# Completion counting for the query and key part stores in the projection stage

A Trainium2 kernel in raw Bass, reviewed for correctness before it was run.

## The reference

~~~python
import numpy as np
import jax
import jax.numpy as jnp
def _softmax(x, axis=-1):
    return jax.nn.softmax(x, axis=axis)
def _gelu(x):
    return jax.nn.gelu(x, approximate=True)
def _silu(x):
    return jax.nn.silu(x)
def _sigmoid(x):
    return jax.nn.sigmoid(x)
def _layernorm(x, axis=-1, eps=1e-05):
    m = jnp.mean(x, axis=axis, keepdims=True)
    v = jnp.var(x, axis=axis, keepdims=True)
    return (x - m) / jnp.sqrt(v + eps)
def _scatter_add(tgt, idx, src, axis=0):
    return tgt.at[idx].add(src)
def _segment_sum(src, seg, n):
    return jax.ops.segment_sum(src, seg, n)
kernel_name = 'mk_lm_tower_d1_tok_ids1024_r4_4f51e9'
def setup_inputs(seed: int=0):
    np.random.seed(seed)
    _w = jnp.asarray
    def _rec_inputs():
        import jax
        import jax.numpy as jnp
        _rk = jax.random.key(seed)
        x = jax.random.randint(jax.random.fold_in(_rk, 1), (8, 256), 0, 200, jnp.int32)
        return x
    x = _rec_inputs()
    def _L0_tok_setup():
        import jax, jax.numpy as jnp
        import numpy as np
        NUM_LEVELS = 32
        SCALE = 0.15
        OPEN_TOKENS = jnp.array([40, 91, 123], dtype=jnp.int32)
        CLOSE_TOKENS = jnp.array([41, 93, 125], dtype=jnp.int32)
        def _compute_levels(token_ids, num_levels):
            is_open = (token_ids[..., None] == OPEN_TOKENS).any(-1)
            is_close = (token_ids[..., None] == CLOSE_TOKENS).any(-1)
            delta = is_open.astype(jnp.int32) - is_close.astype(jnp.int32)
            def step(lvl, d):
                lvl = jnp.clip(lvl + d, 0, num_levels - 1)
                return (lvl, lvl)
            init = jnp.zeros(token_ids.shape[0], dtype=jnp.int32)
            _, levels = jax.lax.scan(step, init, delta.T)
            return levels.T
        key = jax.random.key(seed)
        k1, k2 = jax.random.split(key)
        token_ids = jax.random.randint(k1, (8, 2048), 0, 200, dtype=jnp.int32)
        level_emb = jax.random.normal(k2, (NUM_LEVELS, 256), dtype=jnp.float32)
        return {'token_ids': token_ids, 'level_emb': level_emb}
    _L0_tok_all = _L0_tok_setup()
    _L0_tok_in = {k: v for k, v in _L0_tok_all.items() if k in ('level_emb',)}
    del _L0_tok_all
    def _L0_attn_setup():
        import jax, jax.numpy as jnp
        import numpy as np
        import math
        D_MODEL = 256
        NUM_HEADS = 16
        D_K = D_MODEL // NUM_HEADS
        MAX_LEN = 512
        B, S = (2, 256)
        key = jax.random.key(seed)
        ks = jax.random.split(key, 10)
        lin_scale = 1.0 / math.sqrt(D_MODEL)
        Wq = jax.random.uniform(ks[0], (D_MODEL, D_MODEL), jnp.float32, -lin_scale, lin_scale)
        Wk = jax.random.uniform(ks[1], (D_MODEL, D_MODEL), jnp.float32, -lin_scale, lin_scale)
        Wv = jax.random.uniform(ks[2], (D_MODEL, D_MODEL), jnp.float32, -lin_scale, lin_scale)
        Wo = jax.random.uniform(ks[3], (D_MODEL, D_MODEL), jnp.float32, -lin_scale, lin_scale)
        bq = jnp.zeros((D_MODEL,), jnp.float32)
        bk = jnp.zeros((D_MODEL,), jnp.float32)
        bv = jnp.zeros((D_MODEL,), jnp.float32)
        bo = jnp.zeros((D_MODEL,), jnp.float32)
        er_bound = math.sqrt(6.0 / (MAX_LEN + D_K))
        Er = jax.random.uniform(ks[4], (MAX_LEN, D_K), jnp.float32, -er_bound, er_bound)
        x = jax.random.normal(ks[5], (B, S, D_MODEL), jnp.float32)
        return {'x': x, 'Wq': Wq, 'bq': bq, 'Wk': Wk, 'bk': bk, 'Wv': Wv, 'bv': bv, 'Wo': Wo, 'bo': bo, 'Er': Er}
    _L0_attn_all = _L0_attn_setup()
    _L0_attn_in = {k: v for k, v in _L0_attn_all.items() if k in ('Wq', 'bq', 'Wk', 'bk', 'Wv', 'bv', 'Wo', 'bo', 'Er')}
    del _L0_attn_all
    def _L0_ffn_setup():
        import jax, jax.numpy as jnp
        import numpy as np
        D_MODEL = 256
        N_HEADS = 16
        D_HEAD = D_MODEL // N_HEADS
        N_EXPERTS = 8
        TOP_K = 2
        D_FF = 512
        EPS = 1e-06
        def rmsnorm(x, w):
            return x * jax.lax.rsqrt(jnp.mean(x * x, axis=-1, keepdims=True) + EPS) * w
        def swiglu(x, w_gate, w_up, w_down):
            return jax.nn.silu(x @ w_gate) * (x @ w_up) @ w_down
        key = jax.random.key(seed)
        ks = jax.random.split(key, 16)
        s = 0.02
        B, S = (2, 512)
        return {'X': jax.random.normal(ks[0], (B, S, D_MODEL), dtype=jnp.float32), 'norm1_w': jnp.ones((D_MODEL,), jnp.float32), 'norm2_w': jnp.ones((D_MODEL,), jnp.float32), 'wq': jax.random.normal(ks[1], (D_MODEL, D_MODEL), jnp.float32) * s, 'wk': jax.random.normal(ks[2], (D_MODEL, D_MODEL), jnp.float32) * s, 'wv': jax.random.normal(ks[3], (D_MODEL, D_MODEL), jnp.float32) * s, 'wo': jax.random.normal(ks[4], (D_MODEL, D_MODEL), jnp.float32) * s, 'router_w': jax.random.normal(ks[5], (D_MODEL, N_EXPERTS), jnp.float32) * s, 'sh_gate': jax.random.normal(ks[6], (D_MODEL, D_FF), jnp.float32) * s, 'sh_up': jax.random.normal(ks[7], (D_MODEL, D_FF), jnp.float32) * s, 'sh_down': jax.random.normal(ks[8], (D_FF, D_MODEL), jnp.float32) * s, 'e_gate': jax.random.normal(ks[9], (N_EXPERTS, D_MODEL, D_FF), jnp.float32) * s, 'e_up': jax.random.normal(ks[10], (N_EXPERTS, D_MODEL, D_FF), jnp.float32) * s, 'e_down': jax.random.normal(ks[11], (N_EXPERTS, D_FF, D_MODEL), jnp.float32) * s}
    _L0_ffn_all = _L0_ffn_setup()
    _L0_ffn_in = {k: v for k, v in _L0_ffn_all.items() if k in ('norm1_w', 'norm2_w', 'wq', 'wk', 'wv', 'wo', 'router_w', 'sh_gate', 'sh_up', 'sh_down', 'e_gate', 'e_up', 'e_down')}
    del _L0_ffn_all
    return {'x': x, 'L0_tok_level_emb': _L0_tok_in['level_emb'], 'L0_attn_Wq': _L0_attn_in['Wq'], 'L0_attn_bq': _L0_attn_in['bq'], 'L0_attn_Wk': _L0_attn_in['Wk'], 'L0_attn_bk': _L0_attn_in['bk'], 'L0_attn_Wv': _L0_attn_in['Wv'], 'L0_attn_bv': _L0_attn_in['bv'], 'L0_attn_Wo': _L0_attn_in['Wo'], 'L0_attn_bo': _L0_attn_in['bo'], 'L0_attn_Er': _L0_attn_in['Er'], 'L0_ffn_norm1_w': _L0_ffn_in['norm1_w'], 'L0_ffn_norm2_w': _L0_ffn_in['norm2_w'], 'L0_ffn_wq': _L0_ffn_in['wq'], 'L0_ffn_wk': _L0_ffn_in['wk'], 'L0_ffn_wv': _L0_ffn_in['wv'], 'L0_ffn_wo': _L0_ffn_in['wo'], 'L0_ffn_router_w': _L0_ffn_in['router_w'], 'L0_ffn_sh_gate': _L0_ffn_in['sh_gate'], 'L0_ffn_sh_up': _L0_ffn_in['sh_up'], 'L0_ffn_sh_down': _L0_ffn_in['sh_down'], 'L0_ffn_e_gate': _L0_ffn_in['e_gate'], 'L0_ffn_e_up': _L0_ffn_in['e_up'], 'L0_ffn_e_down': _L0_ffn_in['e_down']}
def reference(x, L0_tok_level_emb, L0_attn_Wq, L0_attn_bq, L0_attn_Wk, L0_attn_bk, L0_attn_Wv, L0_attn_bv, L0_attn_Wo, L0_attn_bo, L0_attn_Er, L0_ffn_norm1_w, L0_ffn_norm2_w, L0_ffn_wq, L0_ffn_wk, L0_ffn_wv, L0_ffn_wo, L0_ffn_router_w, L0_ffn_sh_gate, L0_ffn_sh_up, L0_ffn_sh_down, L0_ffn_e_gate, L0_ffn_e_up, L0_ffn_e_down):
    import jax
    import jax.numpy as jnp
    def _L0_tok_ref(token_ids, level_emb):
        import jax, jax.numpy as jnp
        import numpy as np
        NUM_LEVELS = 32
        SCALE = 0.15
        OPEN_TOKENS = jnp.array([40, 91, 123], dtype=jnp.int32)
        CLOSE_TOKENS = jnp.array([41, 93, 125], dtype=jnp.int32)
        def _compute_levels(token_ids, num_levels):
            is_open = (token_ids[..., None] == OPEN_TOKENS).any(-1)
            is_close = (token_ids[..., None] == CLOSE_TOKENS).any(-1)
            delta = is_open.astype(jnp.int32) - is_close.astype(jnp.int32)
            def step(lvl, d):
                lvl = jnp.clip(lvl + d, 0, num_levels - 1)
                return (lvl, lvl)
            init = jnp.zeros(token_ids.shape[0], dtype=jnp.int32)
            _, levels = jax.lax.scan(step, init, delta.T)
            return levels.T
        levels = _compute_levels(token_ids, NUM_LEVELS)
        hierarchy_pos = level_emb[levels]
        return hierarchy_pos * SCALE
    def _L0_attn_ref(x, Wq, bq, Wk, bk, Wv, bv, Wo, bo, Er):
        import jax, jax.numpy as jnp
        import numpy as np
        import math
        D_MODEL = 256
        NUM_HEADS = 16
        D_K = D_MODEL // NUM_HEADS
        MAX_LEN = 512
        B, S = (2, 256)
        Bsz, Slen, Dm = x.shape
        H, dk = (NUM_HEADS, D_K)
        def proj(W, b):
            y = jnp.einsum('bsd,ed->bse', x, W) + b
            return y.reshape(Bsz, Slen, H, dk).transpose(0, 2, 1, 3)
        Q = proj(Wq, bq)
        K = proj(Wk, bk)
        V = proj(Wv, bv)
        AC = jnp.einsum('bhid,bhjd->bhij', Q, K)
        rel_pos = jnp.arange(Slen - 1, -Slen, -1)
        idx = rel_pos + (Slen - 1)
        Er_emb = Er[idx]
        BD_full = jnp.einsum('bhid,md->bhim', Q, Er_emb)
        i_idx = jnp.arange(Slen)[:, None]
        m_idx = Slen - 1 - i_idx + jnp.arange(Slen)[None, :]
        BD = BD_full[:, :, i_idx, m_idx]
        scores = (AC + BD) / math.sqrt(dk)
        attn = jax.nn.softmax(scores, axis=-1)
        out = jnp.einsum('bhij,bhjd->bhid', attn, V)
        out = out.transpose(0, 2, 1, 3).reshape(Bsz, Slen, Dm)
        return jnp.einsum('bsd,ed->bse', out, Wo) + bo
    def _L0_ffn_ref(X, norm1_w, norm2_w, wq, wk, wv, wo, router_w, sh_gate, sh_up, sh_down, e_gate, e_up, e_down):
        import jax, jax.numpy as jnp
        import numpy as np
        D_MODEL = 256
        N_HEADS = 16
        D_HEAD = D_MODEL // N_HEADS
        N_EXPERTS = 8
        TOP_K = 2
        D_FF = 512
        EPS = 1e-06
        def rmsnorm(x, w):
            return x * jax.lax.rsqrt(jnp.mean(x * x, axis=-1, keepdims=True) + EPS) * w
        def swiglu(x, w_gate, w_up, w_down):
            return jax.nn.silu(x @ w_gate) * (x @ w_up) @ w_down
        B, S, d = X.shape
        scale = 1.0 / jnp.sqrt(jnp.asarray(D_HEAD, X.dtype))
        h = rmsnorm(X, norm1_w)
        q = (h @ wq).reshape(B, S, N_HEADS, D_HEAD)
        k = (h @ wk).reshape(B, S, N_HEADS, D_HEAD)
        v = (h @ wv).reshape(B, S, N_HEADS, D_HEAD)
        scores = jnp.einsum('bshd,bthd->bhst', q, k) * scale
        attn = jax.nn.softmax(scores, axis=-1)
        ctx = jnp.einsum('bhst,bthd->bshd', attn, v).reshape(B, S, d)
        X = X + ctx @ wo
        h2 = rmsnorm(X, norm2_w).reshape(B * S, d)
        logits = h2 @ router_w
        probs = jax.nn.softmax(logits, axis=-1)
        topw, topi = jax.lax.top_k(probs, TOP_K)
        topw = jax.nn.softmax(topw, axis=-1)
        combine = jnp.sum(jax.nn.one_hot(topi, N_EXPERTS, dtype=h2.dtype) * topw[..., None], axis=1)
        shared = swiglu(h2, sh_gate, sh_up, sh_down)
        gate = jnp.einsum('td,edf->etf', h2, e_gate)
        up = jnp.einsum('td,edf->etf', h2, e_up)
        eout = jnp.einsum('etf,efd->etd', jax.nn.silu(gate) * up, e_down)
        spec = jnp.einsum('etd,te->td', eout, combine)
        moe_out = (shared + spec).reshape(B, S, d)
        return X + moe_out
    h = _L0_tok_ref(x, L0_tok_level_emb)
    h = h + _L0_attn_ref(_layernorm(h, axis=-1), L0_attn_Wq, L0_attn_bq, L0_attn_Wk, L0_attn_bk, L0_attn_Wv, L0_attn_bv, L0_attn_Wo, L0_attn_bo, L0_attn_Er)
    h = h + _L0_ffn_ref(_layernorm(h, axis=-1), L0_ffn_norm1_w, L0_ffn_norm2_w, L0_ffn_wq, L0_ffn_wk, L0_ffn_wv, L0_ffn_wo, L0_ffn_router_w, L0_ffn_sh_gate, L0_ffn_sh_up, L0_ffn_sh_down, L0_ffn_e_gate, L0_ffn_e_up, L0_ffn_e_down)
    return h
_drawn_inputs = setup_inputs
def setup_inputs(seed=0):
    import zlib
    import numpy as np
    out = dict(_drawn_inputs(seed))
    spreads = {'L0_attn_bq': (0.0, 0.329),
     'L0_attn_bk': (0.0, 2.0),
     'L0_attn_bv': (0.0, 0.1),
     'L0_attn_bo': (0.0, 0.1),
     'L0_ffn_norm1_w': (1.0, 0.6),
     'L0_ffn_norm2_w': (1.0, 0.6)}
    factors = {'L0_attn_Er': 8.0,
     'L0_ffn_wq': 8.0,
     'L0_ffn_wk': 8.0,
     'L0_ffn_router_w': 4.582,
     'L0_ffn_e_gate': 3.769,
     'L0_ffn_e_up': 3.645,
     'L0_ffn_e_down': 3.78,
     'L0_ffn_sh_gate': 2.856,
     'L0_ffn_sh_down': 2.745}
    for name, (base, spread) in spreads.items():
        noise = np.random.default_rng([zlib.crc32(name.encode()), seed]).standard_normal(out[name].shape)
        drawn = base * np.exp(spread * noise) if base else spread * noise
        out[name] = jnp.asarray(drawn.astype(out[name].dtype))
    for name, factor in factors.items():
        out[name] = (out[name] * factor).astype(out[name].dtype)
    return out
~~~

## The kernel before

This version failed with a semaphore race:

~~~text
SemaphoreRace: Activation (I-2505) waits for semaphore $161 pj_moved >= 96, which can be met by SP (I-2184) (incremented it to 80), SP (I-2186) (incremented it to 96) and also by SP (I-2188) (incremented it to 112), SP (I-2190) (incremented it to 128): on hardware the wait may pass after either.
~~~

Parts that the change does not touch are left out, as marked.

~~~python
import concourse.bass as bass
from concourse import mybir
from contextlib import ExitStack
F32 = mybir.dt.float32
F32R = mybir.dt.float32r
BF16 = mybir.dt.bfloat16
I32 = mybir.dt.int32
U32 = mybir.dt.uint32
ALU = mybir.AluOpType
ACT = mybir.ActivationFunctionType
AX = mybir.AxisListType
B, S, D = 8, 256, 256
T = B * S
H, DK = 16, 16
L = 32
E, F = 8, 512
P = 128
NT = T // P
DC = D // P
FC = F // P
QK_SCALE = 1.0 / DK ** 0.5
EMB_SCALE = 0.15
LN_EPS, RMS_EPS = 1e-5, 1e-6
LEFT = (0, 1, 2, 0, 1, 0)
RIGHT = (0, 0, 0, 1, 1, 2)
SLOTS = len(LEFT)
KP = SLOTS * DK
L3 = 3 * L
BP = 2
NPAIR = B // BP
QI = 16
STEPS = P // QI
COLS = BP * H * QI
PADV = 32
RB = 3
ARENA = 4 * H * S
QK_WORDS = RB * H * S
SLOTS_X = (2 * T + E * (P - 1)) // P
NG = H // 4
PAY = 4
DX = D + PAY
# ... lines 42 to 47 left out
class Chain:
    def __init__(self, eng, sem):
        self.eng, self.sem, self.base, self.k, self.trip, self.per = eng, sem, 0, 0, None, 0
    def enter(self, trip, per):
        self.base, self.k, self.trip, self.per = self.base + self.k, 0, trip, per
# ... lines 53 to 55 left out
    def __call__(self, ins, apart=None):
        ins.then_inc(self.sem, 1)
        self.k += 1
        done = self.base + self.k
        self.eng.wait_ge(self.sem, done if self.trip is None else self.trip * self.per + done)
        if apart is not None:
            self.eng.sem_inc(apart)
def build_program(nc, a, outs):
    ctx = ExitStack()
    with ctx:
        def sem(name):
            return ctx.enter_context(nc.semaphore(name))
        def kept(name, shape, dt):
            return ctx.enter_context(nc.sbuf_tensor(name, shape, dt))
        g = Shared()
        g.sem = sem
        g.ps = ctx.enter_context(nc.psum_tensor("ps", [P, 8, 512], F32))
        g.identF = kept("identF", [P, P], F32)
        g.identB = kept("identB", [P, P], BF16)
        g.negIB = kept("negIB", [P, P], BF16)
        g.xs = nc.dram_tensor("expert_in", [SLOTS_X * P, DX], F32, kind="Internal").ap()
        g.qd = nc.dram_tensor("qk_parts", [2, B, 3, D, S], BF16, kind="Internal").ap()
# ... lines 78 to 85 left out
        g.SD = kept("SD", [P, FC, D], F32)
        g.s_sw, g.s_zd = sem("shared_w"), sem("zeroed")
        g.s_ld = [sem("fa_load" + n) for n in names(RB)]
        with ExitStack() as mid:
            g.A = mid.enter_context(nc.sbuf_tensor("arena", [P, ARENA], F32))
            g.QK = g.A[0:KP + 1, 0:QK_WORDS].bitcast(BF16).rearrange("p (r k h t) -> p r k h t", r=RB, k=2, h=H)
            g.OT = mid.enter_context(nc.sbuf_tensor("OT", [P, NT, NG, P], F32))
            with ExitStack() as low:
                def lo(name, shape, dt):
                    return low.enter_context(nc.sbuf_tensor(name, shape, dt))
# ... lines 96 to 114 left out
def tables(nc, g, a):
    sem, ps = g.sem, g.ps
    s_in = [sem("in_" + n) for n in ("tok", "tab", "w", "er", "id", "wo", "bias", "dump")]
    s_dve, s_act, s_pool = sem("tab_dve"), sem("tab_act"), sem("tab_pool")
    s_lv, s_lvp, s_ln, s_xt, s_xtc, s_proj, s_sp, s_qkT, s_qkTc, s_ac, s_er, s_erT, s_idb, s_rs, s_zero = (
        sem("tab_" + n) for n in "levels levelsB norm xT xTc proj split qkT qkTc ac er erT idb rstd zero".split())
    with ExitStack() as c:
        def sb(n, sh, dt):
            return c.enter_context(nc.sbuf_tensor("t_" + n, sh, dt))
# ... lines 124 to 129 left out
        W = g.A[:, 0:3 * DC * D].rearrange("p (n c d) -> p n c d", n=3, c=DC)
        zfill = g.SG[:].rearrange("p c f -> p (c f)")[:, 0:3 * DX]
        dump = sb("dump", [P, 3], F32)
        bias, tab, r1, r2 = (g.A[0:L, (6 + 3 * k) * D:(9 + 3 * k) * D].rearrange("p (n d) -> p n d", n=3) for k in range(4))
        parts = [sb("part" + i, [L, 3, D], BF16) for i in names(3)]
        KT = sb("KT", [L, H, KP], BF16)
        qkT = sb("qkT", [KP, 2, H, L], BF16)
        er, e1, e2 = sb("er", [P, 4, DK], F32), sb("e1", [P, 4, DK], F32), sb("e2", [P, 4, DK], F32)
        eparts = [sb("epart" + i, [P, 4, DK], BF16) for i in names(3)]
        EP = sb("EP", [P, 4, SLOTS, DK], BF16)
# ... lines 140 to 143 left out
        with nc.Block() as block:
            @block.sync
            def _(sp):
# ... lines 147 to 154 left out
                sp.wait_ge(s_zero, 1)
                sp.dma_start(g.xs.rearrange("(n p r) d -> p n (r d)", r=3, p=P), zfill.unsqueeze(1).to_broadcast([P, SLOTS_X // 3, 3 * DX])
                             ).then_inc(g.s_zd, 16)
                sp.wait_ge(s_in[5], 16)
# ... lines 159 to 174 left out
            def _(pool):
                G = nc.gpsimd
# ... lines 177 to 195 left out
            def _(dve):
                do = Chain(dve, s_dve)
                V = nc.vector
# ... lines 199 to 223 left out
                for n in range(3):
                    dve.wait_ge(s_proj, n + 1)
                    do(V.tensor_tensor(tab[:, n], ps[0:L, 5 + n, 0:D], bias[:, n], ALU.add))
                split(V, do, tab[:], r1[:], r2[:], [x[:] for x in parts])
                heads = [[x[:, n].rearrange("p (h d) -> p h d", h=H) for x in parts] for n in range(2)]
                for n in range(SLOTS):
                    at = slice(n * DK, (n + 1) * DK)
# ... lines 231 to 240 left out
                for n in range(3):
                    do(V.tensor_copy(g.V3[n * L:(n + 1) * L], parts[n][:, 2]))
            @block.tensor
            def _(pe):
# ... lines 245 to 275 left out
def level_attention(nc, g):
    sem, ps = g.sem, g.ps
    (s_evac, s_mx, s_tr, s_m, s_qp, s_qb, s_ap, s_ab, s_vp, s_vs, s_pv, s_ot, s_ms, s_apart) = (
        sem("la_" + n) for n in ("evac halfmax turned max q_made q_kept a_made a_kept "
                                 "v_made v_kept pv out init apart").split())
    s_built, s_ready, s_exp = ([sem("la_" + n + k) for k in names(2)] for n in ("built", "ready", "exp"))
    NS = 2 * STEPS
    UN = H // 2
    FIRST = ((6, 7), (2, 3))
    with ExitStack() as c:
        def sb(n, sh, dt):
            return c.enter_context(nc.sbuf_tensor("la_" + n, sh, dt))
        def flat(x, pattern):
            return x[:].rearrange(pattern)
        QB = flat(g.V2, "p t h d -> p (t h d)").bitcast(BF16)[0:KP].rearrange("p (f b h i) -> p f b h i", f=2, b=BP, h=H)
        AQ = flat(g.XS, "p t d -> p (t d)")[:, 0:NT * D].bitcast(BF16)[0:L3].rearrange("p (f b h i) -> p f b h i", f=2, b=BP, h=H)
        rows = flat(g.HS, "p t d -> p (t d)")
        VW = BP * 2 * H * PADV
        Vs = rows[:, 0:VW].rearrange("p (b j h d) -> p b j h d", b=BP, j=2, h=H)
        SA, SM = (rows[:, VW + k * COLS:VW + (k + 1) * COLS].bitcast(BF16).rearrange("p (n c) -> p n c", n=2) for k in range(2))
        m = sb("m", [P, 2, 4], BF16)
        PT = g.A[:].rearrange("p (f j h i) -> p f j h i", f=2, j=2, h=BP * H)
        OHq = g.OH3[0:L].rearrange("p (q b f i) -> p q b f i", b=BP, f=2, i=P)
        XT = ps[:, 4].bitcast(BF16)[:, 0:512]
        with nc.Block() as block:
# ... lines 301 to 306 left out
            def _(pe):
                mm = nc.tensor.matmul
                def make_unit(pair, half, u, made, banks=(6, 7), kept=None):
                    kept = made + 1 if kept is None else kept
                    pe.wait_ge(s_qb, kept)
                    pe.sem_inc(s_apart)
                    rhs = OHq[:, bass.ds(pair, 1), :, half, :]
                    for k in range(2):
                        last = mm(ps[0:KP, banks[0], k * BP * P:(k + 1) * BP * P], g.QT[:, 2 * u + k], rhs, start=True, stop=True)
# ... lines 316 to 321 left out
                def build(pair, n, jh):
# ... lines 323 to 327 left out
                    for b in range(BP):
                        mm(bank[:, b * H * QI:(b + 1) * H * QI], g.OH3[:, bass.ds(pair * (BP * S) + (n // NS * BP + b) * S + jh * P, P)],
                           AQ[:, half, b, :, q0:q0 + QI], start=b == 0, stop=False, skip_group_check=True)
                    cols = bank.rearrange("p (h i) -> p h i", i=QI)
# ... lines 332 to 349 left out
                def make_values(pair, b):
                    pe.wait_ge(s_vs, pair * BP + b + 1)
                    pe.wait_ge(s_ot, pair * 4 + 1)
                    for jh in range(2):
                        last = mm(ps[:, 5, jh * D:(jh + 1) * D], g.OH3[:, bass.ds(pair * (BP * S) + b * S + jh * P, P)], g.V3[:],
                                  start=True, stop=True)
                    last.then_inc(s_vp, 1)
# ... lines 357 to 426 left out
                            act.wait_ge(s_ready[jh], pair * NS + n + 1)
                            nc.scalar.activation(PT[:, half, jh, :, k * QI:(k + 1) * QI],
                                                 ps[:, 2 * (n % 2) + jh].rearrange("p (h i) -> p h i", i=QI),
                                                 ACT.Exp, scale=QK_SCALE).then_inc(s_exp[jh], 1)
                        if k < UN - 1:
                            keep_unit(1 - half, k + 1, pair * (2 * UN) + UN + half * UN + k + 2)
            @block.vector
            def _(dve):
                def keep_unit(half, u, made, bank=6):
                    dve.wait_ge(s_qp, made)
                    nc.vector.tensor_copy(QB[:, half, :, 2 * u:2 * u + 2], ps[0:KP, bank].rearrange("p (h b i) -> p b h i", h=2, b=BP)
                                          ).then_inc(s_qb, 1)
                def keep_out(pair, half, b):
                    dve.wait_ge(s_pv, pair * 4 + half * 2 + b + 1)
                    nc.vector.tensor_copy(g.OT[:, bass.ds(pair * 4 + b * 2 + half, 1)], ps[:, 5].rearrange("p (o g i) -> p o g i", o=1, g=NG)
                                          ).then_inc(s_ot, 1)
                nc.vector.memset(QB[0:1, 0, 0, 0, 0:1], 0.0).then_inc(s_qb, 1)
                nc.vector.memset(g.OT[0:1, 0, 0, 0:1], 0.0).then_inc(s_ot, 1)
                dve.wait_ge(s_qb, 1)
                dve.wait_ge(s_ot, 1)
                for u in range(UN):
                    keep_unit(0, u, u + 1, FIRST[u % 2][0])
                def halves_max(pair, n):
                    dve.wait_ge(s_built[1], pair * NS + n + 1)
                    dve.wait_ge(s_evac, pair * NS + n + 1)
                    nc.vector.tensor_tensor(SM[:, n % 2], ps[:, 2 * (n % 2) + 1], SA[:, n % 2], ALU.max).then_inc(s_mx, 1)
                halves_max(0, 0)
                with dve.Fori(0, NPAIR) as pair:
                    for n in range(NS):
                        half, k = divmod(n, STEPS)
                        dve.wait_ge(s_tr, pair * NS + n + 1)
                        nc.vector.reduce_max(m[:, n % 2], XT.rearrange("p (q j) -> p q j", q=4), AX.X).then_inc(s_m, 1)
                        if k == 0:
                            keep_unit(1 - half, 0, pair * (2 * UN) + UN + half * UN + 1)
                        if n in (NS - 5, NS - 1):
                            keep_out(pair, 0, int(n == NS - 1))
                        halves_max(pair, n + 1)
                        if k < UN - 1:
                            keep_unit(1 - half, k + 1, pair * (2 * UN) + UN + half * UN + k + 2)
                    for b in range(BP):
                        keep_out(pair, 1, b)
GT = 2
GN = NT // GT
GC = GT * P
def pe_turn_rows(nc, pe, g, s, i):
    pe.wait_ge(s.ots, i + 1)
    if not first(i):
        pe.wait_ge(s.at, i)
    for k in range(GT):
        for grp in range(NG):
            last = nc.tensor.transpose(g.ps[:, k, grp * P:(grp + 1) * P], s.OTs[:, k, grp], g.identF[:])
    last.then_inc(s.rows, 1)
def pe_turn_att(nc, pe, g, s, i):
    pe.wait_ge(s.at, i + 1)
    if not first(i):
        pe.wait_ge(s.attc, i)
    for k in range(GT):
        for c in range(DC):
            last = nc.tensor.transpose(g.ps[:, 2, c * GC + k * P:c * GC + (k + 1) * P], s.AT[:, k, c * P:(c + 1) * P], g.identF[:])
    last.then_inc(s.att, 1)
def act_keep_att(nc, act, g, s, i, s_h):
    act.wait_ge(s.att, i + 1)
    if not first(i):
        act.wait_ge(s_h, i)
    nc.scalar.activation(s.ATT[:], g.ps[:, 2].rearrange("p (c t) -> p c t", c=DC), ACT.Copy).then_inc(s.attc, 1)
def dve_fetch_sums(nc, dve, g, s, i):
    nc.vector.tensor_copy(s.OTs[:], g.OT[:, bass.ds(i * GT, GT)]).then_inc(s.ots, 1)
def dve_divide_heads(nc, dve, g, s, i):
    dve.wait_ge(s.rows, i + 1)
    if not first(i):
        dve.wait_ge(s.at, i)
    rows = g.ps[:, 0:GT].rearrange("p k (h d) -> p (k h) d", d=PADV)
    nc.vector.reciprocal(s.rec[:], rows[:, :, DK]).then_inc(s.recip, 1)
    dve.wait_ge(s.recip, i + 1)
    if not first(i):
        dve.wait_ge(s.att, i)
    nc.vector.tensor_tensor(s.AT[:].rearrange("p k (h d) -> p (k h) d", d=DK), rows[:, :, 0:DK],
                            s.rec[:].unsqueeze(2).to_broadcast([P, GT * H, DK]), ALU.mult).then_inc(s.at, 1)
def head_buffers(g, c, nc, tag):
    def sb(n, sh):
        return c.enter_context(nc.sbuf_tensor(tag + n, sh, F32))
    s = Shared()
    s.OTs, s.AT, s.ATT, s.rec = sb("OTs", [P, GT, NG, P]), sb("AT", [P, GT, D]), sb("ATT", [P, DC, GC]), sb("rec", [P, GT * H])
    s.ots, s.rows, s.recip, s.at, s.att, s.attc = (g.sem(tag + n) for n in ("ots", "rows", "recip", "at", "att", "attc"))
    return s
def project(nc, g, a):
    sem, ps = g.sem, g.ps
    (s_h, s_hs, s_var, s_rs, s_x, s_ms, s_r2, s_hn, s_ht, s_htc, s_moved, s_v, s_vk, s_dv, s_half, s_apart) = (
        sem("pj_" + n) for n in "h hs var rs x ms r2 hn ht htc moved v vkept dve half apart".split())
    s_q, s_hi, s_r1, s_mi, s_lo = ([sem("pj_" + n + k) for k in "qk"] for n in ("made_", "high_", "rest_", "mid_", "low_"))
    with ExitStack() as c:
        def sb(n, sh, dt):
            return c.enter_context(nc.sbuf_tensor("pj_" + n, sh, dt))
        s = head_buffers(g, c, nc, "pj_")
        st, mv, half = sb("st", [P, GT, 6], F32), sb("mv", [P, GT, 8], F32), sb("half", [P, GT], F32)
        hn, hT = sb("hn", [P, GT, D], F32), sb("hT", [P, DC, GC], F32)
        w1 = sb("w1", [P, D], F32)
        W = sb("W", [P, 3, DC, D], F32)
        r1 = sb("r1", [P, 2, DC * GC], F32)
        parts = g.A[:, QK_WORDS:QK_WORDS + 6 * DC * GC].bitcast(BF16).rearrange("p (r k a x) -> p r k a x", r=2, k=2, a=3)
        qd = g.qd.rearrange("k b a (m p) t -> k p b (a m) t", p=P)
        with nc.Block() as block:
            @block.sync
            def _(sp):
                sp.dma_start(w1[:], a["w1"]).then_inc(s_moved, 16)
                for n, w in enumerate((a["wq"], a["wk"], a["wv"])):
                    sp.dma_start(W[:, n], w).then_inc(s_moved, 16)
                def store(t, r):
                    for k in range(2):
                        sp.wait_ge(s_lo[k], t + 1)
                        sp.dma_start(qd[k, :, bass.ds(t, 1)], parts[:, r, k].rearrange("p a (m t) -> p (a m) t", m=DC).unsqueeze(1)).then_inc(s_moved, 16)
                for t in range(GN):
                    store(t, t % 2)
                sp.wait_ge(s_moved, 64 + GN * 32)
            @block.gpsimd
            def _(pool):
                nc.gpsimd.memset(half[:], -0.5).then_inc(s_half, 1)
                pool.wait_ge(s_half, 1)
                def powers(t):
                    pool.wait_ge(s_var, t + 1)
                    nc.gpsimd.tensor_tensor(mv[:, :, 3], mv[:, :, 2], half[:], ALU.pow).then_inc(s_rs, 1)
                    pool.wait_ge(s_ms, t + 1)
                    nc.gpsimd.tensor_tensor(mv[:, :, 5], mv[:, :, 4], half[:], ALU.pow).then_inc(s_r2, 1)
                def low(i, n):
                    pool.wait_ge(s_mi[n], i + 1)
                    nc.gpsimd.tensor_tensor(parts[:, i % 2, n, 2], r1[:, n], parts[:, i % 2, n, 1], ALU.subtract).then_inc(s_lo[n], 1)
                powers(0)
                for t in range(GN - 1):
                    powers(t + 1)
                    for n in range(2):
                        low(t, n)
                for n in range(2):
                    low(GN - 1, n)
            @block.tensor
            def _(pe):
                mm = nc.tensor.matmul
                def output(i):
                    pe.wait_ge(s.attc, i + 1)
                    if not first(i):
                        pe.wait_ge(s_hs, i)
                    for k in range(GT):
                        out = ps[:, 3, k * D:(k + 1) * D]
                        for cc in range(DC):
                            mm(out, s.ATT[:, cc, k * P:(k + 1) * P], g.WoT[:, cc], start=cc == 0, stop=False)
                        last = mm(out, g.OH3[:, bass.ds(i * GC + k * P, P)], g.R3[:], start=False, stop=True)
                    last.then_inc(s_h, 1)
                def turn_normed(i):
                    pe.wait_ge(s_hn, i * GT + GT)
                    for k in range(GT):
                        for cc in range(DC):
                            last = nc.tensor.transpose(ps[:, 4, cc * GC + k * P:cc * GC + (k + 1) * P], hn[:, k, cc * P:(cc + 1) * P], g.identF[:])
                    last.then_inc(s_ht, 1)
                def query_key(i, n):
                    pe.wait_ge(s_htc, i + 1)
                    pe.wait_ge(s_r1[n], i + 1)
                    for m in range(DC):
                        for cc in range(DC):
                            last = mm(ps[:, 5 + n, m * GC:(m + 1) * GC], W[:, n, cc, m * P:(m + 1) * P], hT[:, cc], start=cc == 0, stop=cc == DC - 1)
                    last.then_inc(s_q[n], 1)
                def value(i):
                    pe.wait_ge(s_vk, i + 1)
                    for k in range(GT):
                        for cc in range(DC):
                            last = mm(ps[:, 7, k * D:(k + 1) * D], hT[:, cc, k * P:(k + 1) * P], W[:, 2, cc], start=cc == 0, stop=cc == DC - 1)
                    last.then_inc(s_v, 1)
                for i in range(2):
                    pe_turn_rows(nc, pe, g, s, i)
                    if i == 1:
                        output(0)
                    pe_turn_att(nc, pe, g, s, i)
                pe.wait_ge(s_moved, 64)
                def trip(t, ahead):
                    if ahead:
                        pe_turn_rows(nc, pe, g, s, t + 2)
                    output(t + 1)
                    turn_normed(t)
                    if ahead:
                        pe_turn_att(nc, pe, g, s, t + 2)
                    for n in range(2):
                        query_key(t, n)
                    value(t)
                with pe.Fori(0, GN - 2) as t:
                    trip(t, True)
                trip(GN - 2, False)
                turn_normed(GN - 1)
                query_key(GN - 1, 0)
                query_key(GN - 1, 1)
                value(GN - 1)
            @block.scalar
            def _(act):
                def copy(out, in_):
                    return nc.scalar.activation(out, in_, ACT.Copy)
                def residual(i):
                    act.wait_ge(s_h, i + 1)
                    copy(g.HS[:, bass.ds(i * GT, GT)], ps[:, 3].rearrange("p (k d) -> p k d", d=D)).then_inc(s_hs, 1)
                def turned(i):
                    act.wait_ge(s_ht, i + 1)
                    copy(hT[:], ps[:, 4].rearrange("p (c t) -> p c t", c=DC)).then_inc(s_htc, 1)
                def high(i, n):
                    act.wait_ge(s_q[n], i + 1)
                    if i >= 2:
                        act.wait_ge(s_moved, (i - 1) * 32 + 64)
                    copy(parts[:, i % 2, n, 0], ps[:, 5 + n]).then_inc(s_hi[n], 1)
                def mid(i, n):
                    act.wait_ge(s_r1[n], i + 2)
                    copy(parts[:, i % 2, n, 1], r1[:, n]).then_inc(s_mi[n], 1)
                def value(i):
                    act.wait_ge(s_v, i + 1)
                    copy(g.V2[:, bass.ds(i * GT, GT)], ps[:, 7].rearrange("p (k h d) -> p k h d", h=H, d=DK)).then_inc(s_vk, 1)
                copy(hT[0:1, 0, 0:1], g.identF[0:1, 0:1]).then_inc(s_vk, 1)
                act.wait_ge(s_vk, 1)
                act_keep_att(nc, act, g, s, 0, s_h)
                residual(0)
                act_keep_att(nc, act, g, s, 1, s_h)
                def trip(t, ahead):
                    residual(t + 1)
                    turned(t)
                    if ahead:
                        act_keep_att(nc, act, g, s, t + 2, s_h)
                    for n in range(2):
                        high(t, n)
                    mid(t, 0)
                    value(t)
                    mid(t, 1)
                    if 2 <= t < 2 + RB:
                        load_packed(g, act, t - 2, t - 2)
                for t in range(GN - 2):
                    trip(t, True)
                trip(GN - 2, False)
                turned(GN - 1)
                for n in range(2):
                    high(GN - 1, n)
                value(GN - 1)
                for n in range(2):
                    mid(GN - 1, n)
            @block.vector
            def _(dve):
                V = nc.vector
                do = Chain(dve, s_dv)
                def rest(i, n):
                    dve.wait_ge(s_hi[n], i + 1)
                    V.tensor_tensor(r1[:, n], ps[:, 5 + n], parts[:, i % 2, n, 0], ALU.subtract).then_inc(s_r1[n], 1)
                def moments(i):
                    dve.wait_ge(s_hs, i + 1)
                    for k in range(GT):
                        do(V.bn_stats(st[:, k], g.HS[:, bass.ds(i * GT + k, 1)].rearrange("p o d -> p (o d)")), s_apart)
                        do(V.bn_aggr(mv[:, k, 0:2], st[:, k]))
                    V.tensor_scalar(mv[:, :, 2], mv[:, :, 1], LN_EPS, None, ALU.add).then_inc(s_var, 1)
                def layer_norm(i):
                    dve.wait_ge(s_rs, i + 1)
                    do(V.tensor_tensor(mv[:, :, 6], mv[:, :, 3], mv[:, :, 3], ALU.mult))
                    do(V.tensor_tensor(mv[:, :, 6], mv[:, :, 6], mv[:, :, 1], ALU.mult))
                    V.tensor_scalar(mv[:, :, 4], mv[:, :, 6], RMS_EPS, None, ALU.add).then_inc(s_ms, 1)
                    for k in range(GT):
                        V.tensor_scalar(g.XS[:, bass.ds(i * GT + k, 1), 0:D], g.HS[:, bass.ds(i * GT + k, 1)], mv[:, k, 0:1], mv[:, k, 3:4],
                                        ALU.subtract, ALU.mult).then_inc(s_x, 1)
                def rms_norm(i):
                    dve.wait_ge(s_x, i * GT + GT)
                    dve.wait_ge(s_r2, i + 1)
                    if not first(i):
                        dve.wait_ge(s_ht, i)
                    for k in range(GT):
                        V.scalar_tensor_tensor(hn[:, k:k + 1], g.XS[:, bass.ds(i * GT + k, 1), 0:D], mv[:, k, 5:6], w1[:].unsqueeze(1),
                                               ALU.mult, ALU.mult).then_inc(s_hn, 1)
                for n in range(2):
                    V.memset(r1[0:1, n, 0:1], 0.0).then_inc(s_r1[n], 1)
                    dve.wait_ge(s_r1[n], 1)
                dve_fetch_sums(nc, dve, g, s, 0)
                for i in range(2):
                    dve_divide_heads(nc, dve, g, s, i)
                    dve_fetch_sums(nc, dve, g, s, i + 1)
                moments(0)
                layer_norm(0)
                dve.wait_ge(s_moved, 64)
                rms_norm(0)
                def trip(t, ahead, fetch):
                    if ahead:
                        dve_divide_heads(nc, dve, g, s, t + 2)
                    if fetch:
                        dve_fetch_sums(nc, dve, g, s, t + 3)
                    moments(t + 1)
                    layer_norm(t + 1)
                    rest(t, 0)
                    rms_norm(t + 1)
                    rest(t, 1)
                for t in range(GN - 3):
                    trip(t, True, True)
                trip(GN - 3, True, False)
                trip(GN - 2, False, False)
                for n in range(2):
                    rest(GN - 1, n)
def load_packed(g, eng, b, ring):
    rows = lambda k, a, n: g.qd[k, b, a:a + n].rearrange("a (d h) t -> (a d) h t", h=H)
    for at, n in ((0, 3), (3, 2), (5, 1)):
        to = slice(at * DK, (at + n) * DK)
        eng.dma_start(g.QK[to, ring, 0], rows(0, 0, n)).then_inc(g.s_ld[ring], 16)
        same = g.qd[1, b, RIGHT[at]:RIGHT[at] + 1].rearrange("a (d h) t -> a d (h t)", h=H).to_broadcast([n, DK, H * S])
        eng.dma_start(g.QK[to, ring, 1], same).then_inc(g.s_ld[ring], 16)
def full_attention(nc, g):
    sem, ps = g.sem, g.ps
    (s_sc, s_max, s_mt, s_mtc, s_row, s_lg, s_exp, s_pv, s_ot, s_vs, s_pad) = (
        sem("fa_" + n) for n in "scores max turned minus row less exp pv out values pad".split())
    s_ld, QK = g.s_ld, g.QK
    HP = H // 2
    PAIRS = B * HP
    HALF = HP // 2
    LEAD = HP
    LOADED = 2 * 3 * 16
    with ExitStack() as c:
        def sb(n, sh, dt):
            return c.enter_context(nc.sbuf_tensor("fa_" + n, sh, dt))
        m = sb("m", [P, 2, H, 2], BF16)
        MT = sb("MT", [H, 2, P], BF16)
        PT = g.A[:, QK_WORDS:].rearrange("p (r k j i) -> p r k j i", r=2, k=4, j=2)
        Vs = sb("Vs", [P, 2, 2, H, PADV], F32)
        MX = ps[0:H, 7].bitcast(BF16)[:, 0:P]
# ... lines 743 to 857 left out
def route(nc, g, a):
    sem, ps = g.sem, g.ps
    (s_in, s_h, s_x2, s_var, s_r2, s_hn, s_ht, s_htc, s_h2, s_lg, s_lgk, s_dv, s_half, s_kept, s_apart) = (
        sem("rt_" + n) for n in "in h x2 var r2 hn ht htc h2 logits lkept dve half kept apart".split())
    with ExitStack() as c:
        def sb(n, sh, dt):
            return c.enter_context(nc.sbuf_tensor("rt_" + n, sh, dt))
# ... lines 865 to 868 left out
        with nc.Block() as block:
# ... lines 870 to 877 left out
            def _(pool):
                nc.gpsimd.memset(half[:], -0.5).then_inc(s_half, 1)
                pool.wait_ge(s_half, 1)
                with pool.Fori(0, GN) as t:
                    pool.wait_ge(s_var, t + 1)
                    nc.gpsimd.tensor_tensor(mv[:, :, 4], mv[:, :, 3], half[:], ALU.pow).then_inc(s_r2, 1)
                    pool.wait_ge(s_hn, t * GT + GT)
                    nc.gpsimd.tensor_copy(g.XS[:, bass.ds(t * GT, GT), 0:D], hn[:]).then_inc(s_kept, 1)
            @block.tensor
            def _(pe):
# ... lines 888 to 929 left out
            def _(act):
                def turned(i):
                    act.wait_ge(s_ht, i + 1)
                    nc.scalar.activation(hT[:], ps[:, 4].rearrange("p (c t) -> p c t", c=DC), ACT.Copy).then_inc(s_htc, 1)
                    act.wait_ge(s_htc, i + 1)
                    nc.scalar.activation(g.H2T[:, :, bass.ds(i * GC, GC)], hT[:], ACT.Copy).then_inc(s_h2, 1)
                    act.wait_ge(s_h2, i + 1)
                for i in range(2):
# ... lines 938 to 944 left out
            def _(dve):
                V = nc.vector
                do = Chain(dve, s_dv)
                def moments(i):
                    dve.wait_ge(s_h, i + 1)
                    if not first(i):
                        dve.wait_ge(s_hn, i * GT)
                    V.tensor_tensor(X2[:], ps[:, 3].rearrange("p (k d) -> p k d", d=D), g.XS[:, bass.ds(i * GT, GT), 0:D], ALU.add).then_inc(s_x2, 1)
                    dve.wait_ge(s_x2, i + 1)
                    for k in range(GT):
# ... lines 955 to 958 left out
                    V.tensor_scalar(mv[:, :, 3], mv[:, :, 2], RMS_EPS, None, ALU.add).then_inc(s_var, 1)
                    do(V.tensor_tensor(g.HS[:, bass.ds(i * GT, GT)], g.HS[:, bass.ds(i * GT, GT)], X2[:], ALU.add))
                def rms_norm(i):
                    dve.wait_ge(s_r2, i + 1)
# ... lines 963 to 967 left out
                def keep_logits(i):
                    dve.wait_ge(s_lg, i + 1)
                    V.tensor_copy(g.LG[:, bass.ds(i * GT, GT)], ps[:, 5, 0:GT * E].rearrange("p (k e) -> p k e", e=E)).then_inc(s_lgk, 1)
                V.memset(g.LG[0:1, 0, 0:1], 0.0).then_inc(s_lgk, 1)
                dve.wait_ge(s_lgk, 1)
# ... lines 973 to 994 left out
def experts(nc, g, a, outs):
    sem, ps = g.sem, g.ps
    (s_hid, s_sil, s_act_, s_y, s_acc, s_out, s_c, s_m, s_cnt, s_dv, s_pos, s_sc) = (
        sem("ex_" + n) for n in "hidden silu act y acc out consts member count dve places scattered".split())
    (s_xT, s_xTc, s_g, s_u, s_si, s_h, s_hT, s_hTc, s_yd, s_yk, s_pay, s_apart) = (
        sem("slot_" + n) for n in "xT xTc gate up silu hid hidT hidTc down ykept payload apart".split())
    s_d, s_e, s_dd, s_ee = (sem("top_" + n) for n in "diff exp diff2 exp2".split())
    s_w = sem("ex_w")
    s_x = [sem("slot_x" + n) for n in names(2)]
    s_add = [sem("slot_added" + n) for n in names(2)]
    NS = SLOTS_X
    with ExitStack() as c:
        def sb(n, sh, dt):
            return c.enter_context(nc.sbuf_tensor("ex_" + n, sh, dt))
        WG, WU, WD = sb("WG", [P, E, DC, F], F32), sb("WU", [P, E, DC, F], F32), sb("WD", [P, E, FC, D], F32)
        SG, SU, SD = g.SG, g.SU, g.SD
# ... lines 1011 to 1024 left out
        with nc.Block() as block:
            @block.sync
            def _(sp):
# ... lines 1028 to 1038 left out
                def load_slot(s, n):
                    sp.wait_ge(s_xT, s - 1)
                    sp.wait_ge(s_pay, s - 1)
                    sp.dma_start(XR[:, n], g.xs[bass.ds(s * P, P)]).then_inc(s_x[n], 16)
                load_slot(2, 0)
                with sp.Fori(0, NS // 2 - 1) as t:
# ... lines 1045 to 1047 left out
            def _(pool):
                pool.wait_ge(s_pos, 1)
                for t in range(NT):
                    for n in range(2):
                        nc.gpsimd.indirect_dma_start(out=g.xs, out_offset=bass.IndirectOffsetOnAxis(ap=pidx[:, n, t:t + 1], axis=0),
                                                     in_=g.XS[:, t], in_offset=None).then_inc(s_sc, 16)
                def add_slot(s, n, before):
# ... lines 1055 to 1057 left out
                    pool.sem_inc(s_apart)
                    nc.gpsimd.indirect_dma_start(out=outs, out_offset=bass.IndirectOffsetOnAxis(ap=to[:, n:n + 1], axis=0),
                                                 in_=Y[:, n], in_offset=None, compute_op=ALU.add).then_inc(s_add[n], 16)
                pool.wait_ge(s_out, 64)
# ... lines 1062 to 1068 left out
            def _(pe):
# ... lines 1070 to 1111 left out
                def gate_up(s, n, e):
                    pe.wait_ge(s_xTc, s + 1)
                    for w, bk, s_done in ((flatG, 0, s_g), (flatU, 2, s_u)):
                        for cc in range(DC):
                            last = mm(ps[:, bk + n], xT[:, n, cc], w[:, bass.ds(e + cc * F, F)], start=cc == 0, stop=cc == 1)
                        last.then_inc(s_done, 1)
                def turn_hidden(s, n):
# ... lines 1119 to 1122 left out
                def down_slot(s, n, e):
                    pe.wait_ge(s_hTc, s + 1)
                    pe.wait_ge(s_yk, s + 1)
                    for f in range(FC):
                        last = mm(ps[:, 5, 0:D], hT[:, n, f], flatD[:, bass.ds(e + f * D, D)], start=f == 0, stop=f == FC - 1)
                    last.then_inc(s_yd, 1)
                def expert_of(s):
                    return pe.value_load(eid[0:1, bass.ds(s, 1)], min_val=0, max_val=(E - 1) * DC * F)
                e = expert_of(0)
                turn_x(0, (0, 16, False))
# ... lines 1133 to 1146 left out
            def _(act):
                A = nc.scalar.activation
# ... lines 1149 to 1168 left out
            def _(dve):
                V = nc.vector
# ... lines 1171 to 1176 left out
                flat = lambda x: x[:].rearrange("p e t -> p (e t)")
                per_e = lambda x: x[:].unsqueeze(2).to_broadcast([P, E, NT])
                def largest(f):
                    for t in range(f * NT // FC, (f + 1) * NT // FC):
                        do(V.max(v8[:, t], g.LG[:, t]))
                        do(V.max_index(ix[:, t], v8[:, t], g.LG[:, t]))
                def picks():
# ... lines 1184 to 1186 left out
                    for n in range(2):
                        do(V.tensor_tensor(g.pick[:, n], iota[:].unsqueeze(1).to_broadcast([P, NT, E]),
                                           fx[:, :, n:n + 1].to_broadcast([P, NT, E]), ALU.is_equal))
                    V.memset(ones[:], 1.0).then_inc(s_m, 1)
# ... lines 1191 to 1205 left out
                def places():
# ... lines 1207 to 1223 left out
                    V.tensor_copy(pidx[:], pf[:]).then_inc(s_pos, 1)
                    do(V.tensor_tensor(ce[:], tile_no[:], incl[:].unsqueeze(1).to_broadcast([P, NS, E]), ALU.is_ge))
                    do(V.reduce_sum(ef[:], ce[:], AX.X))
                    do(V.tensor_scalar(ef[:], ef[:], float(E - 1), None, ALU.min))
# ... lines 1228 to 1250 left out
                def payload(s, n, loaded):
                    dve.wait_ge(s_x[n], loaded)
                    own = ef[:, bass.ds(s, 1)]
                    V.scalar_tensor_tensor(part[:, n, 0:1], XR[:, n, D + 1:D + 2], own, XR[:, n, D + 2:D + 3], ALU.is_equal, ALU.mult)
                    do(V.scalar_tensor_tensor(part[:, n, 1:2], XR[:, n, D + 1:D + 2], own, XR[:, n, D + 3:D + 4], ALU.not_equal, ALU.mult))
# ... lines 1256 to 1284 left out
def kernel(**inputs):
# ... lines 1286 to 1313 left out
    aps = {n: nc.dram_tensor("in_" + n, v.shape, mybir.dt.from_np(v.dtype), kind="ExternalInput").ap() for n, v in arrays.items()}
    out = nc.dram_tensor("out", [T + P, D], F32, kind="ExternalOutput").ap()
# ... lines 1316 to 1319 left out
~~~

## The change

The projection stage splits queries and keys into three bf16 parts, held in a two-slot ring, and stores them to DRAM. Each ring slot now gets its own completion semaphore, so the scalar engine waits only for the stores of the slot it is about to overwrite. The weight loads keep `s_moved` to themselves. The same wait also covers the early packed loads for the next stage, and the sync engine drains both slot semaphores at the end.

~~~diff
--- before.py
+++ after.py
@@ -513,8 +513,9 @@
     sem, ps = g.sem, g.ps
     (s_h, s_hs, s_var, s_rs, s_x, s_ms, s_r2, s_hn, s_ht, s_htc, s_moved, s_v, s_vk, s_dv, s_half, s_apart) = (
         sem("pj_" + n) for n in "h hs var rs x ms r2 hn ht htc moved v vkept dve half apart".split())
     s_q, s_hi, s_r1, s_mi, s_lo = ([sem("pj_" + n + k) for k in "qk"] for n in ("made_", "high_", "rest_", "mid_", "low_"))
+    s_st = [sem("pj_stored" + n) for n in names(2)]
     with ExitStack() as c:
         def sb(n, sh, dt):
             return c.enter_context(nc.sbuf_tensor("pj_" + n, sh, dt))
         s = head_buffers(g, c, nc, "pj_")
@@ -533,12 +534,13 @@
                     sp.dma_start(W[:, n], w).then_inc(s_moved, 16)
                 def store(t, r):
                     for k in range(2):
                         sp.wait_ge(s_lo[k], t + 1)
-                        sp.dma_start(qd[k, :, bass.ds(t, 1)], parts[:, r, k].rearrange("p a (m t) -> p (a m) t", m=DC).unsqueeze(1)).then_inc(s_moved, 16)
+                        sp.dma_start(qd[k, :, bass.ds(t, 1)], parts[:, r, k].rearrange("p a (m t) -> p (a m) t", m=DC).unsqueeze(1)).then_inc(s_st[r], 16)
                 for t in range(GN):
                     store(t, t % 2)
-                sp.wait_ge(s_moved, 64 + GN * 32)
+                for r in range(2):
+                    sp.wait_ge(s_st[r], GN // 2 * 32)
             @block.gpsimd
             def _(pool):
                 nc.gpsimd.memset(half[:], -0.5).then_inc(s_half, 1)
                 pool.wait_ge(s_half, 1)
@@ -624,9 +626,9 @@
                     copy(hT[:], ps[:, 4].rearrange("p (c t) -> p c t", c=DC)).then_inc(s_htc, 1)
                 def high(i, n):
                     act.wait_ge(s_q[n], i + 1)
                     if i >= 2:
-                        act.wait_ge(s_moved, (i - 1) * 32 + 64)
+                        act.wait_ge(s_st[i % 2], i // 2 * 32)
                     copy(parts[:, i % 2, n, 0], ps[:, 5 + n]).then_inc(s_hi[n], 1)
                 def mid(i, n):
                     act.wait_ge(s_r1[n], i + 2)
                     copy(parts[:, i % 2, n, 1], r1[:, n]).then_inc(s_mi[n], 1)
~~~

## The check

The check is the build for the chip, then a run in the instruction-level simulator with its race detector on. The run must end, and the outputs must be finite and agree with the reference within bounds. The ways it can end:

A. it passes
B. a data race: two accesses to the same memory (SBUF, PSUM or DRAM) that nothing orders, a PSUM bank conflict among them
C. a semaphore race: a wait that different increments can meet, or an increment or clear that is not ordered with a wait and can change what the wait sees
D. deadlock or hang: instructions wait on each other for ever, whether the build finds the cycle, the simulator stops, or the run times out
E. NaN or inf turns up in an output or on the way
F. wrong values: finite, but they differ from the reference by more than the check allows
G. a read of memory that was never written or still holds another tile's data, or an access out of bounds
H. the build refuses the kernel: no space, an operand or instruction that the hardware rules do not allow, or a check of the builder such as low-precision accumulation
I. the chip stops the program with an error

## The review, before the run

**New counts.** GN = 8. Slot r receives four `store` calls of two DMAs, so `s_st[r]` ends at 4·32 = 128. The final wait is `GN // 2 * 32` = 128.

`high(i, n)` waits for `i // 2 * 32`. That gives i=2,3: 32; i=4,5: 64; i=6,7: 96. Each value is exactly the sum of all earlier stores to that slot.

**Can a later store meet the wait?** `store(i)` needs `s_lo[k] >= i+1`. That follows `low(i)`, then `mid(i)`, and `mid(i)` comes after both `high(i, 0)` and `high(i, 1)` in Activation order. So no later increment can satisfy the wait, and the reported race is closed. This matches the Trainium skill's "DMA: Bandwidth & Descriptors", which asks for one semaphore per in-flight slot.

**`s_moved`.** It now receives only four loads, 64 in total. PE and DVE both wait for 64. Safe.

**DRAM `qd`.** `load_packed(g, act, t - 2, t - 2)` at t=2,3,4 reads batches 0,1,2. `high(t)` has just waited for `store(t-2)`. The target `QK` lies in arena words 0..12287 and `parts` in 12288..15359, so they are disjoint. Each load adds six 16s to its own `s_ld[ring]`, 96 = `LOADED`. Safe.

**`parts`.** `high(i)` waits for both k stores of `store(i-2)`. Those imply that `low`, `mid` and `rest` of i-2 are finished. Safe.

**PSUM.**
- Banks 0 and 1 are guarded by `s.at`, bank 2 by `s.attc`, bank 3 by `s_hs`.
- Bank 4 is guarded by the earlier `query_key` wait on `s_htc`.
- Banks 5 and 6 are guarded by `s_r1`, bank 7 by `s_vk`.

**`hT`, `hn`, `mv`.** `turned(i)` follows `value(i-1)` through `s_ht`. `rms_norm` waits for `s_ht`. The `mv` columns are ordered by `s_var`, `s_rs`, `s_ms`, `s_r2`. Safe.

**Deadlock.** `high(t)` needs `low(t-2)`, which needs `powers(t-1)` and `mid(t-2)`, both from earlier trips. No cycle.

**Semaphore budget.** `pj_moved` is $161. If numbering is sequential, the visible later semaphores plus two end near $249, below 256.

**`r1`, the least trusted place.** It has one buffer per n. DVE `rest(i, n)` writes it. Activation `mid(i, n)` and Pool `low(i, n)` read it. `rest(i+1, n)` waits only on `s_hi[n] >= i+2`. That covers `mid(i, n)` by Activation order, but not Pool's `low(i, n)`.

In the steady state an indirect edge saves it. DVE `trip(s)` runs `layer_norm(s+1)` before `rest(s, 0)`, and that waits `s_rs >= s+2` from `powers(s+1)`. Pool issues `powers(s+1)` after `low(s-1, *)`. So `rest(s)` follows `low(s-1)` for s = 1..6.

The tail has no such edge. After `trip(GN - 2, False, False)` DVE runs `rest(7, 0)` and `rest(7, 1)` with no further `layer_norm`. DVE's last news from Pool is `s_rs >= 8` and `s_r2 >= 8`, both from `powers(7)`. Pool's last loop iteration is `powers(7)`, `low(6, 0)`, `low(6, 1)`, so both reads come after that.

The other paths into `rest(7, n)`:
- `high(7, n)` waits `s_st[1] >= 96`, which proves `store(5)` and hence `low(5)`.
- `store(6)` is on `s_st[0]`, and nobody waits for its fourth pair before the drain.
- `query_key(7, n)` waits `s_r1[n] >= 8`, which is `rest(6, n)`.
- `s_lo` is waited on only by SP.

So nothing orders Pool's read of `r1[:, n]` in `low(6, n)` before DVE's write in `rest(7, n)`. In simulated time the read may well finish first, so values could be right. A detector that checks ordering should still object. The old run stopped at trip 2, before this tail could be reached. The old count for `high(7)`, 256, also reached only `store(5)`, so the gap predates the change.

**Numerics.** The change alters no arithmetic. The later stages are partly unseen.

Chances: A 13%, B 70%, C 6%, D 2%, E 1%, F 3%, G 2%, H 3%, I 0%.

Forecast: B

## The result

The version failed with a data race.

~~~text
RaceCondition: Single-core race (core 0)
WRITE(pj_r1) without proper synchronization with prior op READ(pj_r1) which is Pool instruction #62, but this WRITE is only synchronized with Pool instructions through #61.
Prior Instruction I-2278 :  PL TensorTensor wait:S[pj_mid_q]>=7 out=[dt.bfloat16@arena_set+25600:[[32768, 128], [1, 512]]] in=[dt.float32@pj_r1_set:[[1024, 128], [1, 512]], dt.bfloat16@arena_set+25088:[[32768, 128], [1, 512]]] op=AluOpType.subtract  update:S[pj_low_q]++1
Current Instruction I-2910 : DVE TensorTensor wait:S[pj_high_q]>=8 out=[dt.float32@pj_r1_set:[[1024, 128], [1, 512]]] in=[dt.float32@ps_set+2560:[[4096, 128], [1, 512]], dt.bfloat16@arena_set+27648:[[32768, 128], [1, 512]]] op=AluOpType.subtract  update:S[pj_rest_q]++1
~~~

## The repair

A later version passed the same check. Against the failing version:

~~~diff
--- before.py
+++ after.py
@@ -661,18 +661,20 @@
                 value(GN - 1)
                 for n in range(2):
                     mid(GN - 1, n)
             @block.vector
             def _(dve):
                 V = nc.vector
                 do = Chain(dve, s_dv)
                 def rest(i, n):
                     dve.wait_ge(s_hi[n], i + 1)
+                    if i:
+                        dve.wait_ge(s_lo[n], i)
                     V.tensor_tensor(r1[:, n], ps[:, 5 + n], parts[:, i % 2, n, 0], ALU.subtract).then_inc(s_r1[n], 1)
                 def moments(i):
                     dve.wait_ge(s_hs, i + 1)
                     for k in range(GT):
                         do(V.bn_stats(st[:, k], g.HS[:, bass.ds(i * GT + k, 1)].rearrange("p o d -> p (o d)")), s_apart)
                         do(V.bn_aggr(mv[:, k, 0:2], st[:, k]))
                     V.tensor_scalar(mv[:, :, 2], mv[:, :, 1], LN_EPS, None, ALU.add).then_inc(s_var, 1)
                 def layer_norm(i):
                     dve.wait_ge(s_rs, i + 1)
~~~

## Why

The fault is a missing order on `r1`, which has one buffer per `n`. Vector writes it in `rest`; Activation reads it in `mid` and Pool reads it in `low`. The only wait in `rest` is `dve.wait_ge(s_hi[n], i + 1)`. That covers `mid(i - 1, n)` through Activation's program order, but it does not cover Pool's `low(i - 1, n)`.

**The two instructions.**
- The prior one waits `S[pj_mid_q]>=7`. `low(i, n)` waits `i + 1`, so this is `low(6, 0)`.
- Its addresses agree. `parts` starts at 12288 arena words, which is bf16 element 24576. Output 25600 is 1024 past that, `parts[:, 0, 0, 2]`; input 25088 is `parts[:, 0, 0, 1]`.
- The current one waits `S[pj_high_q]>=8`, so it is `rest(7, 0)`. Its input 27648 is 3072 past the start, `parts[:, 1, 0, 0]`, and `ps_set+2560` is bank 5.

**Why earlier trips escape.** Vector's `trip(t)` runs `layer_norm(t + 1)` before `rest(t, 0)`. That waits `dve.wait_ge(s_rs, i + 1)`, raised by `powers(t + 1)`, and Pool issues `powers(t + 1)` after both `low(t - 1, n)`. So `rest(1)` to `rest(6)` are ordered by accident.

**Why the tail does not.** Pool's last loop iteration is `powers(7)`, `low(6, 0)`, `low(6, 1)`. Vector's last waits on Pool are `s_rs >= 8` and, in `rms_norm(7)`, `s_r2 >= 8`, both from `powers(7)`. After `trip(GN - 2, False, False)` come `rest(7, 0)` and `rest(7, 1)` with no further Pool wait.

Other paths reach no further. `high(7, n)` waits `s_st[1] >= 96`, which proves `store(5)` and so `low(5, n)`.

The message says Vector is synchronised with Pool through #61 and the read is #62. This fits #61 being the second operation of `powers(7)` and #62 the `low(6, 0)` behind it. The base of that numbering is not shown.

**The change under review did not create this.** It moved the store counts from `s_moved` to `s_st`. The old tail had the same `rest`, and its `high(7, n)` count of (7 − 1)·32 + 64 = 256 equals the stores through `store(5)`. The old run stopped on `pj_moved >= 96`, the wait of `high(2, n)`, so it never reported on the tail. No semaphore race was reported after the change.

**The repair.** The line that cures it is `dve.wait_ge(s_lo[n], i)`. `low(i, n)` raises `s_lo[n]` to `i + 1`, so `rest(7, 0)` now needs 7, the completion of `low(6, 0)`. `rest(7, 1)` gains the same order against `low(6, 1)`, a pair the tool did not name but which had the same gap.

For i = 1 to 6 the wait restates an order that already held. `if i:` skips i = 0, where no earlier `low` exists. The wait orders the actual reader before the writer, so it is a cure and does not merely silence the check. The repair has no other lines, and the later version passed.

**Not settled.** The report does not show whether the two accesses overlapped in simulated time, or whether any value came out wrong.

## On a chip

It could do harm: nothing in the code makes Vector's `rest(7, n)` wait for Pool's `low(6, n)`, so a late Pool read would take tile 7's remainder and store a wrong third part for tile 6, and no step of the kernel checks for that. The Trainium skill's "Trainium Architecture — The Big Picture" calls unsynchronised access by two engines to the same memory a real hazard. How often the timing would allow it is not shown; Pool has the time of several Activation and TensorE steps to finish first.

## The review in hindsight

The review was right in letter, buffer and instruction pair. The deciding step was to list `r1`'s two readers separately and see that the wait on `s_hi[n]` "covers `mid(i, n)` by Activation order, but not Pool's `low(i, n)`". It then did not stop at the steady state, where `layer_norm(s+1)` supplies an indirect order. It followed the tail and found that Vector's last news from Pool is `powers(7)`, just before `low(6, 0)`.

It also checked the paths that could have closed the gap: `high(7, n)` through `s_st[1] >= 96`, `query_key(7, n)`, and who waits on `s_lo`. It saw that the gap predates the change and had been hidden by the earlier stop. The tool's #61 and #62 match that account, and no real flaw shows in it.

## What to carry to other kernels

For a single buffer with readers on two engines, check that the next write waits for each reader; a wait that covers one by program order may say nothing of the other. Where the order comes only indirectly, through some other stage's semaphore, walk the peeled last trips as well, because that stage may have stopped there. When a change removes the first error a checker reported, read the code past that point afresh, since the earlier run never vouched for it.
